# A change to a kernel

A Trainium2 kernel in raw Bass. Each change is traced through the code before it is run; then its result is given, and at the end why.

## The inputs

From the reference program:

~~~python
kernel_name = 'mk_flamingo_gated_d1_seqx_r4_2591c2'
~~~

The reference program's inputs, by name, type and shape:

~~~text
x: float32 [16, 256, 256]
ctx_1024: float32 [16, 256, 256]
g_xattn: float32 [1]
g_ffn: float32 [1]
L0_xattn_Wq: float32 [256, 256]
L0_xattn_bq: float32 [256]
L0_xattn_Wk: float32 [256, 256]
L0_xattn_bk: float32 [256]
L0_xattn_Wv: float32 [256, 256]
L0_xattn_bv: float32 [256]
L0_xattn_Wo: float32 [256, 256]
L0_xattn_bo: float32 [256]
L0_ffn_Wr: float32 [256, 8]
L0_ffn_br: float32 [8]
L0_ffn_W1: float32 [8, 256, 1024]
L0_ffn_b1: float32 [8, 1024]
L0_ffn_W2: float32 [8, 1024, 256]
L0_ffn_b2: float32 [8, 256]
~~~

## The kernel

This version passes the check below. Parts that the changes do not touch are left out, as marked.

~~~python
from contextlib import ExitStack
import concourse.bass as bass
from concourse import mybir
ALU = mybir.AluOpType
ACT = mybir.ActivationFunctionType
AX = mybir.AxisListType
F32 = mybir.dt.float32
F16 = mybir.dt.float16
BF16 = mybir.dt.bfloat16
I32 = mybir.dt.int32
ds = bass.ds
P = 128
EPS = 1e-5
WSCALE = 256.0
HSCALE = 16.0
Q_TERM = [0, 0, 1, 1, 0, 2]
K_TERM = [0, 1, 0, 1, 2, 0]
NTERM = len(Q_TERM)
def flamingo(nc, x, ctx_in, g_xattn, g_ffn, Wq, bq, Wk, bk, Wv, bv, Wo, bo, Wr, br, W1, b1, W2, b2, out):
    NB, L, D = x.shape
    E, _, H = W1.shape
    NH, DH = 16, D // 16
    C = L // P
    M = D // P
    HC = H // P
    T = NB * L
    NI = T // P
    SUB = 2
    TS = SUB * P
    NT = (2 * T + E * (TS - 1)) // TS
    NS = NT * SUB
# ... lines 32 to 36 left out
    with ctx:
        def sem(name):
            return ctx.enter_context(nc.semaphore(name))
# ... lines 40 to 42 left out
        def sb(name, shape, dt, at=None):
            size = 1
            for s in shape[1:]:
                size *= s
            size *= 2 if dt in (F16, BF16) else 4
            size = -(-size // 32) * 32
            where = cursor if at is None else at
            t = nc.alloc_sbuf_tensor_at(name, shape, dt, offset=where[0])
            where[0] += size
            return t
# ... lines 53 to 56 left out
        ident = sb("ident", [P, P], F32)
# ... lines 58 to 61 left out
        gate1 = sb("gate1", [P, NI], F32)
        gate2 = sb("gate2", [P, NI], F32)
        tanh_x = sb("tanh_x", [P, 1], F32)
        tanh_f = sb("tanh_f", [P, 1], F32)
        slot_token = sb("slot_token", [P, NS], I32)
        slot_dest = sb("slot_dest", [P, NS], I32)
        tile_expert = sb("tile_expert", [1, NT], I32)
        W_KEPT = 6
        wall_at = cursor[0]
        wall = sb("wall", [P, E, 2, 2, M * H], F16)
        over = [cursor[0] - (E - W_KEPT) * 2 * 2 * M * H * 2]
        late = [cursor[0]]
        A = over
# ... lines 75 to 86 left out
        wq = sb("wq", [P, M, D], F32, A)
        wk = sb("wk", [P, M, D], F32, A)
        wv = sb("wv", [P, M, D], F32, A)
        assert A[0] >= late[0]
        wo = sb("wo", [P, M, D], F32, A)
        wr = sb("wr", [P, M, E], F32, A)
        out_bias = sb("out_bias", [P, D], F32, A)
        bo_b = sb("bo_b", [P, D], F32, A)
# ... lines 95 to 105 left out
        negmax = sb("negmax", [P, C, NH], F32, A)
# ... lines 107 to 109 left out
        cn = sb("cn", [P, C, D], F32, A)
        cT = sb("cT", [P, M, L], F32, A)
        xres = sb("xres", [P, C, D], F32, A)
        x1b = sb("x1b", [P, C, D], F32, A)
        xn2b = sb("xn2b", [P, C, D], F32, A)
        wst_at = A[0]
        wst = [sb(f"wst{i}", [P, M * H // 2], F32, A) for i in range(2)]
        assert A[0] <= nc.sbuf_usable_end, (A[0], nc.sbuf_usable_end)
        R = late
        b2_b = sb("b2_b", [P, E, D], F32, R)
        x1_all = sb("x1_all", [P, NI, D], F32, R)
        B0 = [R[0]]
        iota_e = sb("iota_e", [P, E], F32, B0)
        iota_b = sb("iota_b", [P, P], F32, B0)
        iota_h = sb("iota_h", [P, P], F16, B0)
        unused_row = sb("unused_row", [P, NS], F32, B0)
        tok_val = sb("tok_val", [P, NI], F32, B0)
        tok_neg = sb("tok_neg", [P, NI], F32, B0)
        t3 = sb("t3", [P, NI, E], F32, B0)
        oh1 = sb("oh1", [P, NI, E], F32, B0)
        oh2 = sb("oh2", [P, NI, E], F32, B0)
        picked = sb("picked", [P, NI, E], BF16, B0)
        masked = sb("masked", [P, NI, E], F32, B0)
        totals = sb("totals", [P, E, NI], F32, B0)
        before = sb("before", [P, E, NI], F32, B0)
        onesf = sb("onesf", [P, E * NI], F32, B0)
        best1 = sb("best1", [P, NI], F32, B0)
        best2 = sb("best2", [P, NI], F32, B0)
        index = sb("index", [P, NI], F32, B0)
        gexp = sb("gexp", [P, NI], F32, B0)
        e_end = sb("e_end", [P, E + 1], F32, B0)
        e_cnt = sb("e_cnt", [P, E], F32, B0)
        e_int = sb("e_int", [P, E], I32, B0)
        e_tiles = sb("e_tiles", [P, E], F32, B0)
        t_end = sb("t_end", [P, E + 1], F32, B0)
        e_off = sb("e_off", [P, E], F32, B0)
        slot = sb("slot", [P, 2, NI], F32, B0)
        slot_i = sb("slot_i", [P, 2, NI], I32, B0)
        slot_t = sb("slot_t", [P, 2, NI], I32, B0)
        slot_col = sb("slot_col", [P, 2, NI], F32, B0)
        slot_row = sb("slot_row", [P, 2, NI], F32, B0)
        NHOT = 16
        hot_row = sb("hot_row", [P, NHOT, P], F16, B0)
        hot_col = sb("hot_col", [P, NHOT, NS], F16, B0)
        tval = sb("tval", [P, 2, NS], F32, B0)
        tsum = sb("tsum", [P, NS], F32, B0)
# ... lines 156 to 161 stand in the diff
        dest_idx = [sb(f"dest_idx{i}", [P, SUB], I32, C0) for i in range(2)]
        xg = [sb(f"xg{i}", [P, SUB, D], F32, C0) for i in range(2)]
        xh = [sb(f"xh{i}", [P, M, TS], F16, C0) for i in range(2)]
        xl = [sb(f"xl{i}", [P, M, TS], F16, C0) for i in range(2)]
        hid = [sb(f"hid{i}", [P, HC // 2, TS], F32, C0) for i in range(2)]
        hh = [sb(f"hh{i}", [P, HC, TS], F16, C0) for i in range(2)]
        hl = [sb(f"hl{i}", [P, HC, TS], F16, C0) for i in range(2)]
        yb = [sb(f"yb{i}", [P, SUB, D], F32, C0) for i in range(2)]
        assert C0[0] <= nc.sbuf_usable_end, C0[0]
        D0 = [wall_at]
        DT = 4
        y1b = [sb(f"y1b{i}", [P, DT, D], F32, D0) for i in range(NI // DT)]
        y2b = [sb(f"y2b{i}", [P, DT, D], F32, D0) for i in range(NI // DT)]
        assert D0[0] <= over_at, D0[0]
        banks = ctx.enter_context(nc.psum_tensor("banks", [P, 8, 512], F32))
        def bank(i):
            return banks[:, i, :]
# ... lines 179 to 206 left out
        av_mm, av_evac = sem("av_mm"), sem("av_evac")
        tok_done, cn_ready = sem("tok_done"), sem("cn_ready")
        cT_done, cT_evac, o_done = sem("cT_done"), sem("cT_evac"), sem("o_done")
        xb_ready, x1_ready, xn2_ready = sem("xb_ready"), sem("x1_ready"), sem("xn2_ready")
        x1_stored, xn2_stored = sem("x1_stored"), sem("xn2_stored")
# ... lines 212 to 223 stand in the diff
        picked_ready, rank_done = sem("picked_ready"), sem("rank_done")
        hot_ready, hot_used, lists_ready = sem("hot_ready"), sem("hot_used"), sem("lists_ready")
        idx_ready, dest_ready = sem("idx_ready"), sem("dest_ready")
        xg_full = [sem(f"xg_full{i}") for i in range(2)]
        gT_done, xh_ready, xl_ready = sem("gT_done"), sem("xh_ready"), sem("xl_ready")
# ... lines 229 to 236 left out
        def hold(eng, s, v):
            eng.wait_ge(s, v)
            if not isinstance(v, int):
                eng.sem_inc(passed, 1)
        def wait(eng, s, v):
            if isinstance(v, int) and v <= 0:
                return
            hold(eng, s, v) if eng.engine in HOLDS else eng.wait_ge(s, v)
# ... lines 245 to 252 left out
        assert NB // 2 - 2 == W_KEPT
        def tiles(eng, step, extra, chain=None, per_step=0):
            laps = (NT - 1) // 2 - 1
# ... lines 256 to 264 left out
            for j in range(2 * laps, NT + extra):
                step(j, j // 2, j % 2)
        def there(j, ahead=0):
            return not isinstance(j, int) or 0 <= j + ahead < NT
        def weight_at(e, w, part, a, b):
            return wall[:, ds(e, 1), w, part, a:b].rearrange("p e n -> p (e n)")
        LATE = [(e, w, half) for e in range(W_KEPT, E) for w in range(2) for half in range(2)]
        HALF = M * H // 2
        def weight_rows(e, w, half):
            if w == 0:
                return W1[e, half * P:(half + 1) * P, :]
            return W2[e, half * H // 2:(half + 1) * H // 2, :].rearrange("(c p) n -> p c n", p=P)
        def stage_view(buf, w):
            return buf[:, :] if w == 0 else buf[:, :].rearrange("p (c n) -> p c n", n=D)
        block = ctx.enter_context(nc.Block())
        @block.sync
        def _(sp):
# ... lines 282 to 286 left out
            def store_part(n, par, name):
                src, cut_, stored, full = (kparts, k_split, k_stored, ks_full) if name == "k" else (qparts, q_split, q_stored, qs_full)
                wait(sp, full, 16 * NTERM * (n - 1))
                hold(sp, cut_, n + 1)
                sp.dma_start(part_d[name][par].rearrange("s (m p) t -> p s m t", p=P), src[:]).then_inc(stored, 16)
            def load_part(n, par, name):
                terms, stored, dst, full = (K_TERM, k_stored, ks, ks_full) if name == "k" else (Q_TERM, q_stored, qs, qs_full)
# ... lines 294 to 311 left out
            for dst, w in ((wq, Wq), (wk, Wk), (wv, Wv), (wo, Wo), (wr, Wr)):
                sp.dma_start(dst[:], w.rearrange("(m p) n -> p m n", p=P)).then_inc(consts, 16)
            for i, b in enumerate((bq, bk, bv)):
                sp.dma_start(oT[E * HC + i * M:E * HC + (i + 1) * M, 0, 0:P], b.rearrange("(m p) -> m p", p=P)).then_inc(consts, 16)
            sp.dma_start(bo_b[:], bo.partition_broadcast(P)).then_inc(consts, 16)
            sp.dma_start(br_b[:], br.partition_broadcast(P)).then_inc(consts, 16)
            sp.dma_start(oT[0:E * HC, 0, 0:P], b1.rearrange("e (c p) -> (e c) p", p=P)).then_inc(consts, 16)
# ... lines 319 to 322 left out
            def body(t, par, weights, ahead):
# ... lines 324 to 330 left out
                if weights:
                    for w in range(2):
                        e = t - 1
                        wait(sp, w_lo[w], 2 * (t - 1) + par)
# ... lines 335 to 338 left out
                        sp.dma_start(stage_view(wst[w], w), src).then_inc(w_full[w], 16)
# ... lines 340 to 356 left out
            for i, (e, w, half) in enumerate(LATE):
# ... lines 358 to 360 left out
                if i == 1:
                    results(NB - 1)
                    hold(sp, lg_evac, NB)
                    hold(sp, x1_stored, 16 * NB)
                    hold(sp, xn2_stored, 16 * NB)
                    sp.dma_start(b2_b[:].rearrange("p e d -> p (e d)"), b2.rearrange("e d -> (e d)").partition_broadcast(P)).then_inc(b2_full, 16)
                if i >= 2:
                    hold(sp, late_lo, i - 1)
                sp.dma_start(stage_view(wst[i % 2], w), weight_rows(e, w, half)).then_inc(late_full[i % 2], 16)
            sp.dma_start(x1_all[:], x1_d.rearrange("(i p) d -> p i d", p=P)).then_inc(x1_full, 16)
            hold(sp, y_sent[0], 16 * SUB * ((NT + 1) // 2))
            hold(sp, y_sent[1], 16 * SUB * (NT // 2))
# ... lines 373 to 375 left out
            hold(sp, out_sent, 16 * (NI // DT))
        @block.gpsimd
        def _(pool):
            chain = [0, 0]
            def link(ins):
                chain[0] += 1
                ins.then_inc(pool_chain, 1)
                hold(pool, pool_chain, chain[0] + chain[1])
# ... lines 384 to 386 left out
            nc.gpsimd.memset(ident[:], 0.0)
# ... lines 388 to 390 left out
            hold(pool, pool_const, 1)
            for i in range(2):
                nc.gpsimd.memset(vaug[i][:, :, :, DH:DH + 1], 1.0)
            nc.gpsimd.affine_select(out=ident[:], in_=ident[:], compare_op=ALU.not_equal, fill=1.0, base=0,
# ... lines 395 to 397 left out
            def cut(src, dst):
                link(nc.gpsimd.tensor_tensor(rest[:], src[:], dst[:, 0], ALU.subtract))
                link(nc.gpsimd.tensor_copy(dst[:, 1], rest[:]))
                return nc.gpsimd.tensor_tensor(dst[:, 2], rest[:], dst[:, 1], ALU.subtract)
            def inverse_root(n, which):
                hold(pool, var_ready[which], n + 1)
                nc.gpsimd.tensor_tensor(rstd[which][:], var_eps[which][:], minus_half[:], ALU.pow).then_inc(rstd_ready[which], 1)
            def cut_k(n):
                hold(pool, k_evac, n + 1)
                wait(pool, q_split, n)
                cut(yk, kparts).then_inc(k_split, 1)
            def cut_q(n):
                hold(pool, q_evac, n + 1)
                hold(pool, k_split, n + 1)
                cut(yq, qparts).then_inc(q_split, 1)
            def residual(n):
                hold(pool, xres_full, 16 * (n + 1))
                if isinstance(n, int) and n == 0:
                    hold(pool, obias_ready, 1)
                nc.gpsimd.tensor_tensor(xres[:], xres[:], out_bias[:].unsqueeze(1).broadcast_to([P, C, D]),
                                        ALU.add).then_inc(xb_ready, 1)
            hold(pool, pool_ready, 1)
            inverse_root(0, 0)
            inverse_root(1, 0)
            cut_k(0)
            cut_q(0)
            def body(t, par, weights, ahead):
                n = 2 * t + par
                post = not isinstance(n, int) or n > 0
                if ahead:
                    cut_k(n + 1)
                if post:
# ... lines 430 to 436 stand in the diff
            PER_BODY = 4
            body(0, 0, False, 2)
            body(0, 1, False, 2)
            with pool.Fori(1, NB // 2 - 1) as t:
                chain[1] = (t - 1) * (2 * PER_BODY)
# ... lines 442 to 444 left out
                assert chain[0] == was + 2 * PER_BODY
# ... lines 446 to 449 left out
            inverse_root(NB - 1, 1)
            hold(pool, lg_evac, NB)
            hold(pool, x1_stored, 16 * NB)
            hold(pool, xn2_stored, 16 * NB)
            nc.gpsimd.iota(iota_e[:], [[1, E]], base=-E, channel_multiplier=0, allow_small_or_imprecise_dtypes=True)
            nc.gpsimd.iota(iota_b[:], [[1, P]], base=0, channel_multiplier=0, allow_small_or_imprecise_dtypes=True)
            nc.gpsimd.iota(iota_h[:], [[1, P]], base=0, channel_multiplier=0, allow_small_or_imprecise_dtypes=True)
            nc.gpsimd.iota(unused_row[:], [[P, NS]], base=2 * T - T // 2, channel_multiplier=1, allow_small_or_imprecise_dtypes=True)
# ... lines 458 to 464 stand in the diff
                hold(pool, idx_ready, j + 1)
                wait(pool, gT_done, j - 1)
                for s in range(SUB):
                    nc.gpsimd.indirect_dma_start(xg[par][:, s, :], None, xn2_d,
                                                 bass.IndirectOffsetOnAxis(gather_idx[par][:, s:s + 1], 0)).then_inc(xg_full[par], 16)
            def destinations(j, lap, par):
                wait(pool, y_sent[par], 16 * SUB * lap)
                nc.gpsimd.tensor_copy(dest_idx[par][:], slot_dest[:, ds(j * SUB, SUB)]).then_inc(dest_ready, 1)
                hold(pool, dest_ready, j + 1)
            def scatter(j, par, s):
                hold(pool, y_ready, SUB * j + s + 1)
                nc.gpsimd.indirect_dma_start(y_d, bass.IndirectOffsetOnAxis(dest_idx[par][:, s:s + 1], 0),
# ... lines 477 to 482 stand in the diff
                if there(j, -2):
                    scatter(j - 2, i, 1)
                if there(j, -1):
                    destinations(j - 1, t + (i - 1) // 2, 1 - i)
# ... lines 487 to 489 left out
        def _(act):
            act.dma_start(tanh_x[:], g_xattn.partition_broadcast(P)).then_inc(tanh_ready, 16)
            act.dma_start(tanh_f[:], g_ffn.partition_broadcast(P)).then_inc(tanh_ready, 16)
            act.wait_ge(tanh_ready, 32)
            nc.scalar.activation(tanh_x[:], tanh_x[:], ACT.Tanh).then_inc(tanh_ready, 1)
            nc.scalar.activation(tanh_f[:], tanh_f[:], ACT.Tanh).then_inc(tanh_ready, 1)
            act.wait_ge(b1t_done, 1)
            nc.scalar.activation(bias_col[:].rearrange("p i m -> p (i m)"), banks[:, 7, E * HC:E * HC + 3 * M], ACT.Copy).then_inc(biases_ready, 1)
            nc.scalar.activation(b1_col[:], banks[:, 7, 0:E * HC], ACT.Copy, scale=HSCALE).then_inc(biases_ready, 1)
            act.wait_ge(biases_ready, 1)
            act.wait_ge(pool_ready, 1)
            for m in range(M):
                ins = nc.scalar.activation(probs[0][:, m, 0:P], ident[:], ACT.Identity, bias=bias_col[:, 2, m:m + 1], scale=0.0)
            ins.then_inc(bvcol_ready, 1)
            def norm_T(n):
                act.wait_ge(xT_done, n + 1)
                wait(act, q_done, n)
                nc.scalar.activation(xnT[:].rearrange("p m t -> p (m t)"), bank(1), ACT.Copy).then_inc(xT_evac, 1)
            def context_T(n):
                act.wait_ge(ctxT_done, n + 1)
                wait(act, v_done, n)
                nc.scalar.activation(ctxT[:].rearrange("p m t -> p (m t)"), bank(0), ACT.Copy).then_inc(ctxT_evac, 1)
            def biased(n, which, src, done, split, stored, dst, parts_, evac):
# ... lines 513 to 515 left out
                for m in range(M):
                    nc.scalar.activation(dst[:, m, :], banks[:, src, m * L:(m + 1) * L], ACT.Identity,
                                         bias=bias_col[:, which, m:m + 1])
                for m in range(M):
                    ins = nc.scalar.activation(parts_[:, 0, m, :], banks[:, src, m * L:(m + 1) * L], ACT.Identity,
                                               bias=bias_col[:, which, m:m + 1])
                ins.then_inc(evac, 1)
            def values(n, par):
                act.wait_ge(v_done, n + 1)
                wait(act, av_mm, 8 * (n - 1))
                for c in range(C):
                    ins = nc.scalar.activation(vaug[par][:, c, :, 0:DH], banks[:, 2, c * D:(c + 1) * D].rearrange("p (h d) -> p h d", d=DH), ACT.Copy)
# ... lines 528 to 532 left out
            def attended_T(n):
                act.wait_ge(cT_done, n + 1)
                wait(act, lg_done, n)
                nc.scalar.activation(cT[:].rearrange("p m t -> p (m t)"), bank(3), ACT.Copy).then_inc(cT_evac, 1)
            def norm2_T(n):
                act.wait_ge(x2T_done, n + 1)
                act.wait_ge(o_done, n + 1)
                nc.scalar.activation(cT[:].rearrange("p m t -> p (m t)"), bank(0), ACT.Copy).then_inc(x2T_evac, 1)
# ... lines 541 to 544 left out
            norm_T(1)
            def body(t, par, weights, ahead):
                n = 2 * t + par
                post = not isinstance(n, int) or n > 0
                def high(w):
# ... lines 550 to 555 stand in the diff
                    attended_T(n - 1)
                if weights:
                    high(0)
                    high(1)
                for v in range(8):
                    act.wait_ge(st_done, 8 * n + v + 1)
                    wait(act, av_mm, 8 * n + v - 1)
                    nc.scalar.activation(probs[v % 2][:].rearrange("p h t -> p (h t)"),
                                         banks[:, 2 + 2 * (v % 2):4 + 2 * (v % 2), :].rearrange("p b t -> p (b t)"),
                                         ACT.Exp, scale=float(DH) ** -0.5).then_inc(exp_done, 1)
                    if ahead == 2 and v == 1:
                        context_T(n + 2)
                    if ahead == 2 and v == 4:
                        norm_T(n + 2)
                    if post and v == 5:
                        norm2_T(n - 1)
            bodies(act, body)
            def late_high(i):
                e, w, half = LATE[i]
# ... lines 575 to 580 stand in the diff
            for i in range(1, 2):
                late_high(i)
            act.wait_ge(diff_ready, 1)
            nc.scalar.activation(gexp[:], gexp[:], ACT.Exp).then_inc(gexp_ready, 1)
            for i in range(2, len(LATE)):
                late_high(i)
            act.wait_ge(lists_ready, 3)
            def high_x(j, par):
                act.wait_ge(gT_done, j + 1)
                wait(act, h_done, 4 * (j - 1))
                nc.scalar.activation(xh[par][:].rearrange("p m t -> p (m t)"), bank(4 + par), ACT.Copy,
                                     scale=WSCALE).then_inc(xh_ready, 1)
            def relu(j, e, b):
                half = b // 2
                if b % 2 == 0:
                    wait(act, hl_ready, 2 * (j - 1) + half + 1)
                act.wait_ge(h_done, 4 * j + b + 1)
                for c in (2 * b, 2 * b + 1):
                    ins = nc.scalar.activation(hid[half][:, c % (HC // 2), :], banks[:, b, c % 2 * TS:(c % 2 + 1) * TS],
                                               ACT.Relu, bias=b1_col[:, ds(e * HC + c, 1)], scale=HSCALE / WSCALE / WSCALE)
                ins.then_inc(hid_ready, 1)
            def step(j, t, i):
                if there(j, 1):
                    e = act.value_load(tile_expert[0:1, ds(j + 1, 1)], min_val=0, max_val=E - 1)
# ... lines 605 to 613 left out
            e = act.value_load(tile_expert[0:1, 0:1], min_val=0, max_val=E - 1)
# ... lines 615 to 621 left out
        def _(dve):
            chain = [0, 0]
            def link(ins):
                chain[0] += 1
                ins.then_inc(dve_chain, 1)
                dve.wait_ge(dve_chain, chain[0] + chain[1])
# ... lines 628 to 630 left out
            link(nc.vector.tensor_tensor(out_bias[:], banks[:, 6, 0:D], bo_b[:], ALU.add))
            nc.vector.tensor_scalar(out_bias[:], out_bias[:], tanh_x[:], None, ALU.mult).then_inc(obias_ready, 1)
            def variance(src, which):
# ... lines 634 to 637 left out
                hold(dve, dve_chain, chain[0] + chain[1])
# ... lines 639 to 641 left out
                nc.vector.tensor_scalar(var_eps[which][:], mean_var[which][:, :, 1], EPS, None, ALU.add).then_inc(var_ready[which], 1)
            def normalize(n, src, dst, which, ready):
                dve.wait_ge(rstd_ready[which], n + 1)
                for c in range(C):
                    nc.vector.tensor_scalar(dst[:, c, :], src[:, c, :], mean_var[which][:, c, 0:1], rstd[which][:, c:c + 1],
                                            ALU.subtract, ALU.mult).then_inc(ready, 1)
# ... lines 648 to 653 left out
            def attended(n, c):
                dve.wait_ge(tok_done, 2 * n + c + 1)
                rows = bank(4 + c).rearrange("p (h w) -> p h w", w=32)
                link(nc.vector.reciprocal(recip[c][:].unsqueeze(2), rows[:, :, DH:DH + 1]))
                if c == 0:
                    wait(dve, cT_done, n)
                nc.vector.tensor_tensor(cn[:, c, :].rearrange("p (h d) -> p h d", d=DH), rows[:, :, 0:DH],
                                        recip[c][:].unsqueeze(2).broadcast_to([P, NH, DH]), ALU.mult).then_inc(cn_ready, 1)
            def residual(n):
# ... lines 663 to 665 left out
                for c in range(C):
                    nc.vector.scalar_tensor_tensor(out=x1b[:, c, :], in0=banks[:, 4, c * D:(c + 1) * D], scalar=tanh_x[:],
                                                   in1=xres[:, c, :], op0=ALU.mult, op1=ALU.add).then_inc(x1_ready, 1)
# ... lines 669 to 675 left out
            def router(n):
                dve.wait_ge(lg_done, n + 1)
                nc.vector.tensor_tensor(logits[:, ds(n * C, C), :], banks[:, 1, 0:C * E].rearrange("p (c e) -> p c e", e=E),
                                        br_b[:].unsqueeze(1).broadcast_to([P, C, E]), ALU.add).then_inc(lg_evac, 1)
            def reduce(n, u):
                hp, c = u // 2, u % 2
                dve.wait_ge(mx_done, 16 * n + u + 1)
                if u % 8 == 0:
                    wait(dve, nm_done, 2 * n - 1 + u // 8)
                nc.vector.tensor_reduce(negmax[:, c, 2 * hp:2 * hp + 2], bank(u % 2).rearrange("p (h k) -> p h k", k=L),
                                        AX.X, ALU.max, negate=True).then_inc(mx_red, 1)
            def max_row(n, s):
# ... lines 688 to 705 stand in the diff
                        attended(n - 1, u - 5)
                    if u == 10:
                        max_row(n, 0)
                    if post and u == 13:
                        residual(n - 1)
                max_row(n, 1)
                if ahead == 2:
# ... lines 713 to 715 left out
                for g in range(4):
                    dve.wait_ge(av_mm, 8 * n + 2 * g + 2)
                    if g == 0:
                        wait(dve, tok_done, 2 * n)
                    nc.vector.tensor_copy(oT[:, g, :], banks[:, 6 + g % 2, 0:L]).then_inc(av_evac, 1)
                    if ahead == 2 and g == 0:
# ... lines 722 to 729 stand in the diff
            body(0, 0, False, 2)
            body(0, 1, False, 2)
            with dve.Fori(1, NB // 2 - 1) as t:
                chain[1] = (t - 1) * (2 * PER_BODY)
                was = chain[0]
                body(t, 0, True, 2)
                body(t, 1, True, 2)
                assert chain[0] == was + 2 * PER_BODY, (chain, was)
# ... lines 738 to 742 left out
            residual(NB - 1)
            norm2_stats(NB - 1)
            norm2(NB - 1)
            router(NB - 1)
            dve.wait_ge(iota_ready, 1)
# ... lines 748 to 758 stand in the diff
            def choose(values, best, onehot):
                link(nc.vector.tensor_reduce(best[:], values[:], AX.X, ALU.max))
                link(nc.vector.tensor_tensor(t3[:], values[:], over_e(best[:]), ALU.is_equal))
                link(nc.vector.tensor_tensor(t3[:], t3[:], iota_ie, ALU.mult))
                link(nc.vector.tensor_reduce(index[:], t3[:], AX.X, ALU.min))
                link(nc.vector.tensor_tensor(onehot[:], iota_ie, over_e(index[:]), ALU.is_equal))
            choose(logits, best1, oh1)
            link(nc.vector.scalar_tensor_tensor(out=masked[:], in0=oh1[:], scalar=-BIG, in1=logits[:], op0=ALU.mult, op1=ALU.add))
            choose(masked, best2, oh2)
            nc.vector.tensor_tensor(picked[:], oh1[:], oh2[:], ALU.add).then_inc(picked_ready, 1)
            nc.vector.tensor_tensor(gexp[:], best2[:], best1[:], ALU.subtract).then_inc(diff_ready, 1)
# ... lines 770 to 773 left out
            link(nc.vector.tensor_tensor_scan(bef, onesf[:], tot, 0.0, ALU.mult, ALU.add))
            link(nc.vector.memset(e_end[:, 0:1], 0.0))
            link(nc.vector.tensor_copy(e_end[:, 1:E + 1], before[:, :, NI - 1]))
            link(nc.vector.tensor_tensor(bef, bef, tot, ALU.subtract))
            link(nc.vector.tensor_tensor(e_cnt[:], e_end[:, 1:E + 1], e_end[:, 0:E], ALU.subtract))
            link(nc.vector.tensor_scalar(e_int[:], e_cnt[:], float(TS - 1), None, ALU.add))
            link(nc.vector.tensor_scalar(e_int[:], e_int[:], TS.bit_length() - 1, None, ALU.arith_shift_right))
            link(nc.vector.tensor_copy(e_tiles[:], e_int[:]))
            link(nc.vector.memset(t_end[:, 0:1], 0.0))
            link(nc.vector.tensor_tensor_scan(t_end[:, 1:E + 1], onesf[:, 0:E], e_tiles[:], 0.0, ALU.mult, ALU.add))
            link(nc.vector.scalar_tensor_tensor(out=e_off[:], in0=t_end[:, 0:E], scalar=float(TS), in1=e_end[:, 0:E],
                                                op0=ALU.mult, op1=ALU.subtract))
            link(nc.vector.tensor_tensor(t3[:], before[:].rearrange("p e i -> p i e"),
                                         e_off[:].unsqueeze(1).broadcast_to([P, NI, E]), ALU.add))
            link(nc.vector.tensor_tensor(t3[:], bank(0)[:, 0:NI * E].rearrange("p (i e) -> p i e", e=E), t3[:], ALU.add))
            for k, oh in enumerate((oh1, oh2)):
                link(nc.vector.tensor_tensor(oh[:], oh[:], t3[:], ALU.mult))
                link(nc.vector.tensor_reduce(slot[:, k, :], oh[:], AX.X, ALU.add))
# ... lines 792 to 796 left out
            link(nc.vector.tensor_scalar(tok_neg[:], tok_val[:], 0.0, None, ALU.is_ge))
            link(nc.vector.tensor_tensor(tok_val[:], tok_val[:], tok_neg[:], ALU.add))
            for n in range(2 * NI):
                k, i = n // NI, n % NI
                if n >= NHOT:
                    dve.wait_ge(hot_used, n - NHOT + 1)
# ... lines 803 to 819 stand in the diff
            link(nc.vector.tensor_scalar(tflag[:], tsum[:], 0.0, None, ALU.is_gt))
# ... lines 821 to 830 stand in the diff
                dve.wait_ge(xh_ready, j + 1)
                nc.vector.scalar_tensor_tensor(out=xl[par][:].rearrange("p m t -> p (m t)"), in0=bank(4 + par), scalar=WSCALE,
                                               in1=xh[par][:].rearrange("p m t -> p (m t)"), op0=ALU.mult,
                                               op1=ALU.subtract).then_inc(xl_ready, 1)
            def cut_hidden(j, par, half):
                dve.wait_ge(hid_ready, 4 * j + 2 * (half + 1))
                if half == 0:
                    wait(dve, y_done, SUB * (j - 1))
                cs = slice(half * (HC // 2), (half + 1) * (HC // 2))
                nc.vector.tensor_copy(hh[par][:, cs, :], hid[half][:]).then_inc(hh_ready, 1)
                dve.wait_ge(hh_ready, 2 * j + half + 1)
                nc.vector.tensor_tensor(hl[par][:, cs, :], hid[half][:], hh[par][:, cs, :], ALU.subtract).then_inc(hl_ready, 1)
            def result(j, lap, par, s, e):
                dve.wait_ge(y_done, SUB * j + s + 1)
                if s == 0:
                    wait(dve, y_sent[par], 16 * SUB * lap)
                link(nc.vector.scalar_tensor_tensor(out=yb[par][:, s, :], in0=banks[:, 6 + s, 0:D], scalar=1.0 / HSCALE / WSCALE,
                                                    in1=b2_b[:, ds(e, 1), :].rearrange("p e d -> p (e d)"), op0=ALU.mult, op1=ALU.add))
                nc.vector.scalar_tensor_tensor(out=yb[par][:, s, :], in0=banks[:, 6 + s, D:2 * D], scalar=1.0 / HSCALE / WSCALE,
                                               in1=yb[par][:, s, :], op0=ALU.mult, op1=ALU.add).then_inc(y_ready, 1)
            low_x(0, 0)
            low_x(1, 1)
            for half in range(2):
                cut_hidden(0, 0, half)
            def step(j, t, i):
                if there(j, -1):
                    e = dve.value_load(tile_expert[0:1, ds(j - 1, 1)], min_val=0, max_val=E - 1)
# ... lines 858 to 862 left out
                if there(j, 1):
                    for half in range(2):
                        cut_hidden(j + 1, 1 - i, half)
            tiles(dve, step, 1, chain, SUB)
            dve.wait_ge(x1_full, 16)
            for i in range(NI // DT):
                dve.wait_ge(y_back[i], 32)
                for k in range(DT):
                    n = i * DT + k
                    ins = nc.vector.scalar_tensor_tensor(out=y1b[i][:, k, :], in0=y1b[i][:, k, :], scalar=gate1[:, n:n + 1],
                                                         in1=x1_all[:, n, :], op0=ALU.mult, op1=ALU.add)
                link(ins)
                for k in range(DT):
                    n = i * DT + k
                    ins = nc.vector.scalar_tensor_tensor(out=y1b[i][:, k, :], in0=y2b[i][:, k, :], scalar=gate2[:, n:n + 1],
                                                         in1=y1b[i][:, k, :], op0=ALU.mult, op1=ALU.add)
                ins.then_inc(out_ready, 1)
        @block.tensor
        def _(pe):
            pe.wait_ge(pool_ready, 1)
            pe.wait_ge(consts, 16 * N_CONST)
            NV = E * HC + 3 * M
            nc.tensor.transpose(banks[:, 7, 0:NV], oT[0:NV, 0, 0:P], ident[0:NV, 0:NV]).then_inc(b1t_done, 1)
            pe.wait_ge(bvcol_ready, 1)
            for m in range(M):
                ins = nc.tensor.matmul(banks[:, 6, 0:D], probs[0][:, m, 0:P], wo[:, m, :], start=(m == 0), stop=(m == M - 1))
            ins.then_inc(bvwo_done, 1)
            def turn(src, dst_bank, done):
                for c in range(C):
                    for m in range(M):
                        ins = nc.tensor.transpose(banks[:, dst_bank, m * L + c * P:m * L + (c + 1) * P], src[:, c, m * P:(m + 1) * P], ident[:])
# ... lines 894 to 904 left out
            def project_T(w, src, dst_bank, m):
                for k in range(M):
                    ins = nc.tensor.matmul(banks[:, dst_bank, m * L:(m + 1) * L], w[:, k, m * P:(m + 1) * P], src[:, k, :],
# ... lines 908 to 931 left out
            def v(n, c):
                if c == 0:
                    wait(pe, exp_done, 8 * (n - 2) + 7)
                for m in range(M):
                    ins = nc.tensor.matmul(banks[:, 2, c * D:(c + 1) * D], ctxT[:, m, c * P:(c + 1) * P], wv[:, m, :],
# ... lines 937 to 939 left out
            def scores_max(n, par, u):
# ... lines 941 to 955 left out
                for i in range(2):
                    h = 2 * hp + i
                    ins = nc.tensor.matmul(banks[:, u % 2, i * L:(i + 1) * L], qs[par][0:KR, h, c * P:(c + 1) * P], ks[par][0:KR, h, :],
                                           start=True, stop=True)
                ins.then_inc(mx_done, 1)
            def turn_max(n, s, nxt):
                pe.wait_ge(mx_red, 16 * n + 8 * (s + 1))
                if s == 0:
                    if nxt:
                        pe.wait_ge(k_evac, n + 2)
                    else:
                        pe.wait_ge(av_evac, 4 * n)
# ... lines 968 to 974 stand in the diff
                if v_ in (0, 4):
                    pe.wait_ge(row_full[v_ // 4], 16 * (n + 1))
                if v_ == 0 and nxt:
                    pe.wait_ge(v_evac, n + 2)
# ... lines 979 to 984 left out
                for j in range(4):
                    h = 4 * g + j
                    ins = nc.tensor.matmul(banks[:, 2 + 2 * (v_ % 2) + j // 2, (j % 2) * L:(j % 2 + 1) * L],
                                           ks[par][0:KR + 1, h, c * P:(c + 1) * P], qs[par][0:KR + 1, h, :], start=True, stop=True)
                ins.then_inc(st_done, 1)
            def attend(n, par, v_, nxt):
# ... lines 991 to 1000 left out
                for j in range(4):
                    ins = nc.tensor.matmul(banks[32 * j:32 * j + 32, 6 + g % 2, 0:L], vaug[par][:, c, 4 * g + j, :],
                                           probs[v_ % 2][:, j, :], start=(c == 0), stop=(c == C - 1))
                ins.then_inc(av_mm, 1)
            def turn_out(n, c):
                pe.wait_ge(av_evac, 4 * (n + 1))
                pe.wait_ge(exp_done, 8 * (n + 1))
                for g in range(4):
                    ins = nc.tensor.transpose(banks[:, 4 + c, g * P:(g + 1) * P], oT[:, g, c * P:(c + 1) * P], ident[:])
# ... lines 1010 to 1013 left out
            def output(n, c):
                if c == 0:
                    pe.wait_ge(cT_evac, n + 1)
                for m in range(M):
                    ins = nc.tensor.matmul(banks[:, 4, c * D:(c + 1) * D], cT[:, m, c * P:(c + 1) * P], wo[:, m, :],
# ... lines 1019 to 1021 left out
            def norm2_T(n, ahead):
                pe.wait_ge(xn2_ready, 2 * (n + 1))
                if ahead == 2:
                    pe.wait_ge(ctxT_evac, n + 4)
                turn(xn2b, 0, x2T_done)
            def router(n, ahead):
                pe.wait_ge(x2T_evac, n + 1)
                if ahead == 2:
                    pe.wait_ge(xT_evac, n + 4)
                for c in range(C):
                    for m in range(M):
                        ins = nc.tensor.matmul(banks[:, 1, c * E:(c + 1) * E], cT[:, m, c * P:(c + 1) * P], wr[:, m, :],
# ... lines 1034 to 1045 left out
            def body(t, par, weights, ahead):
                n = 2 * t + par
                post = not isinstance(n, int) or n > 0
                for u in range(16):
                    scores_max(n, par, u)
                    if ahead:
                        if u < 2:
                            k(n + 1, u)
                        elif u < 4:
                            q(n + 1, u - 2)
                        elif u in (6, 7):
                            v(n + 1, u - 6)
                    if post:
                        if u in (4, 5):
                            turn_out(n - 1, u - 4)
                        elif u == 8:
                            attended_T(n - 1)
                        elif u in (11, 12):
                            output(n - 1, u - 11)
                    if u == 9:
                        turn_max(n, 0, ahead > 0)
                    if u in (13, 15):
                        scores(n, par, (u - 13) // 2, ahead > 0, post)
                turn_max(n, 1, ahead > 0)
                for v_ in range(8):
                    if v_ >= 2:
                        scores(n, par, v_, ahead > 0, post)
                    if v_ >= 1:
                        attend(n, par, v_ - 1, ahead > 0)
                    if ahead == 2 and v_ == 1:
                        context_T(n + 2, t + 1, par)
                    if ahead == 2 and v_ == 4:
                        norm_T(n + 2)
                    if post and v_ == 5:
                        norm2_T(n - 1, ahead)
                    if post and v_ == 7:
                        router(n - 1, ahead)
                attend(n, par, 7, ahead > 0)
# ... lines 1084 to 1092 left out
            flat = picked[:].rearrange("p i e -> p (i e)")
            nc.tensor.matmul(banks[:, 0, 0:NI * E], tri[:], flat, start=True, stop=True)
            nc.tensor.matmul(banks[:, 1, 0:NI * E], ones[:], flat, start=True, stop=True).then_inc(rank_done, 1)
            for n in range(2 * NI):
                kk, i = n // NI, n % NI
# ... lines 1098 to 1105 stand in the diff
                for s in range(SUB):
                    for m in range(M):
                        ins = nc.tensor.transpose(banks[:, 4 + par, m * TS + s * P:m * TS + (s + 1) * P], xg[par][:, s, m * P:(m + 1) * P], ident[:])
                ins.then_inc(gT_done, 1)
            def first(j, par, e, c):
# ... lines 1111 to 1114 left out
                dst = banks[:, c // 2, c % 2 * TS:(c % 2 + 1) * TS]
                for m in range(M):
                    a = m * H + c * P
                    hi, lo = weight_at(e, 0, 0, a, a + P), weight_at(e, 0, 1, a, a + P)
                    nc.tensor.matmul(dst, hi, xh[par][:, m, :], start=(m == 0), stop=False)
                    nc.tensor.matmul(dst, hi, xl[par][:, m, :], start=False, stop=False)
                    ins = nc.tensor.matmul(dst, lo, xh[par][:, m, :], start=False, stop=(m == M - 1))
                if c % 2 == 1:
                    ins.then_inc(h_done, 1)
            def second(j, par, e, s, c):
                if c == 0:
                    pe.wait_ge(hl_ready, 2 * (j + 1))
                    wait(pe, y_ready, SUB * (j - 1) + s + 1)
                both = wall[:, ds(e, 1), 1, 0:2, c * D:(c + 1) * D].rearrange("p e s n -> p (e s) n")
                mm = [(banks[:, 6 + s, 0:2 * D], hh[par], both), (banks[:, 6 + s, 0:D], hl[par], both[:, 0, :])]
                for k, (dst, h_, w_) in enumerate(mm if c == 0 else mm[::-1]):
                    ins = nc.tensor.matmul(dst, h_[:, c, s * P:(s + 1) * P], w_, start=(c == 0 and k == 0), stop=(c == HC - 1 and k == 1))
                if c == HC - 1:
# ... lines 1133 to 1138 stand in the diff
            def step(j, t, i):
                if there(j, 1):
                    e1 = pe.value_load(tile_expert[0:1, ds(j + 1, 1)], min_val=0, max_val=E - 1)
                if there(j, -1):
                    e2 = pe.value_load(tile_expert[0:1, ds(j - 1, 1)], min_val=0, max_val=E - 1)
                for c in range(HC):
                    if there(j, 1):
                        first(j + 1, 1 - i, e1, c)
                    if there(j, -1):
                        for k in range(SUB):
                            n = SUB * c + k
                            second(j - 1, 1 - i, e2, n // HC, n % HC)
                    if there(j, 2) and c == HC // 2:
# ... lines 1152 to 1169 left out
~~~

## The check

Each version is built for the chip and then run in the instruction-level simulator with its race detector on. The run must end, and the outputs must be finite and agree with the reference within bounds. A version can fail by a data race, a semaphore race, a deadlock, NaN or inf, wrong values, a read of memory that it has not written, or a refusal by the build. The simulator fills memory that was never written with NaN and refuses most reads of bytes that still belong to an earlier tile.

## Change 1, to the kernel above

~~~diff
--- before.py
+++ after.py
@@ -156,6 +156,7 @@
         tflag = sb("tflag", [P, NS], F32, B0)
         tfull = sb("tfull", [P, NS], F32, B0)
         te3 = sb("te3", [1, NT, E], F32, B0)
+        te_sum = sb("te_sum", [1, NT], F32, B0)
         assert B0[0] <= wst_at, (B0[0], wst_at)
         C0 = [R[0]]
         gather_idx = [sb(f"gather_idx{i}", [P, SUB], I32, C0) for i in range(2)]
@@ -212,12 +213,12 @@
         x2T_done, x2T_evac = sem("x2T_done"), sem("x2T_evac")
         lg_done, lg_evac = sem("lg_done"), sem("lg_evac")
         w_full = [sem(f"w_full{i}") for i in range(2)]
-        w_hi = sem("w_hi")
+        w_hi, w_scaled = sem("w_hi"), sem("w_scaled")
         w_lo = [sem(f"w_lo{i}") for i in range(2)]
         dve_chain = sem("dve_chain")
         pool_chain = sem("pool_chain")
         late_full = [sem(f"late_full{i}") for i in range(2)]
-        late_hi, late_lo = sem("late_hi"), sem("late_lo")
+        late_hi, late_scaled, late_lo = sem("late_hi"), sem("late_scaled"), sem("late_lo")
         b2_full, x1_full = sem("b2_full"), sem("x1_full")
         iota_ready = sem("iota_ready")
         diff_ready, gexp_ready = sem("diff_ready"), sem("gexp_ready")
@@ -430,7 +431,14 @@
                     residual(n - 1)
                 if ahead:
                     cut_q(n + 1)
-                if ahead == 2:
+                if weights:
+                    for w in range(2):
+                        hold(pool, w_scaled, 2 * (2 * (t - 1) + par) + w + 1)
+                        nc.gpsimd.tensor_tensor(weight_at(t - 1, w, 1, par * HALF, (par + 1) * HALF), wst[w][:],
+                                                weight_at(t - 1, w, 0, par * HALF, (par + 1) * HALF), ALU.subtract).then_inc(w_lo[w], 1)
+                        if w == 0 and ahead == 2:
+                            inverse_root(n + 2, 0)
+                elif ahead == 2:
                     inverse_root(n + 2, 0)
                 if post:
                     inverse_root(n - 1, 1)
@@ -458,7 +466,11 @@
             nc.gpsimd.memset(onesf[:], 1.0)
             nc.gpsimd.iota(tok_val[:], [[P, NI]], base=-T // 2, channel_multiplier=1,
                            allow_small_or_imprecise_dtypes=True).then_inc(iota_ready, 1)
-            hold(pool, lists_ready, 3)
+            for i, (e, w, half) in enumerate(LATE):
+                hold(pool, late_scaled, i + 1)
+                nc.gpsimd.tensor_tensor(wall[:, e, w, 1, half * HALF:(half + 1) * HALF], wst[i % 2][:],
+                                        wall[:, e, w, 0, half * HALF:(half + 1) * HALF], ALU.subtract).then_inc(late_lo, 1)
+            hold(pool, lists_ready, 1)
             def gather(j, lap, par):
                 wait(pool, xg_full[par], 16 * SUB * lap)
                 nc.gpsimd.tensor_copy(gather_idx[par][:], slot_token[:, ds(j * SUB, SUB)]).then_inc(idx_ready, 1)
@@ -477,6 +489,7 @@
                                              yb[par][:, s, :], None).then_inc(y_sent[par], 16)
             gather(0, 0, 0)
             gather(1, 0, 1)
+            hold(pool, lists_ready, 3)
             def step(j, t, i):
                 if there(j, 2):
                     gather(j + 2, t + 1, i)
@@ -550,6 +563,8 @@
                     act.wait_ge(w_full[w], 16 * (2 * (t - 1) + par + 1))
                     nc.scalar.activation(weight_at(t - 1, w, 0, par * HALF, (par + 1) * HALF), wst[w][:], ACT.Copy,
                                          scale=WSCALE).then_inc(w_hi, 1)
+                    act.wait_ge(w_hi, 2 * (2 * (t - 1) + par) + w + 1)
+                    nc.scalar.activation(wst[w][:], wst[w][:], ACT.Copy, scale=WSCALE).then_inc(w_scaled, 1)
                 if ahead:
                     prep(n + 1, 1 - par)
                 if post:
@@ -575,6 +590,8 @@
                 act.wait_ge(late_full[i % 2], 16 * (i // 2 + 1))
                 nc.scalar.activation(wall[:, e, w, 0, half * HALF:(half + 1) * HALF], wst[i % 2][:], ACT.Copy,
                                      scale=WSCALE).then_inc(late_hi, 1)
+                act.wait_ge(late_hi, i + 1)
+                nc.scalar.activation(wst[i % 2][:], wst[i % 2][:], ACT.Copy, scale=WSCALE).then_inc(late_scaled, 1)
             late_high(0)
             attended_T(NB - 1)
             norm2_T(NB - 1)
@@ -688,18 +705,12 @@
                 dve.wait_ge(nm_done, 2 * n + s + 1)
                 wait(dve, row_full[s], 16 * n)
                 nc.vector.tensor_copy(negmax_row[s][:], banks[0:8, 7, 0:L]).then_inc(nm_evac, 1)
-            def low(dst, stage, hi):
-                return nc.vector.scalar_tensor_tensor(out=dst, in0=stage[:], scalar=WSCALE, in1=hi, op0=ALU.mult, op1=ALU.subtract)
             for n in range(2):
                 norm1_stats(n, 0, n)
                 norm1(n, n)
             def body(t, par, weights, ahead):
                 n = 2 * t + par
                 post = not isinstance(n, int) or n > 0
-                def weight_low(w):
-                    dve.wait_ge(w_hi, 2 * (2 * (t - 1) + par) + w + 1)
-                    low(weight_at(t - 1, w, 1, par * HALF, (par + 1) * HALF), wst[w],
-                        weight_at(t - 1, w, 0, par * HALF, (par + 1) * HALF)).then_inc(w_lo[w], 1)
                 for u in range(16):
                     reduce(n, u)
                     if post and u in (5, 6):
@@ -722,8 +733,6 @@
                         norm1(n + 2, par)
                     if post and g == 0:
                         norm2(n - 1)
-                    if weights and g in (1, 2):
-                        weight_low(g - 1)
                     if post and g == 3:
                         router(n - 1)
             PER_BODY = 2 + 2 + 2
@@ -748,11 +757,6 @@
             dve.wait_ge(lg_evac, NB)
             dve.wait_ge(xn2_stored, 16 * NB)
             dve.wait_ge(x1_stored, 16 * NB)
-            def late_low(i):
-                e, w, half = LATE[i]
-                dve.wait_ge(late_hi, i + 1)
-                low(wall[:, e, w, 1, half * HALF:(half + 1) * HALF], wst[i % 2],
-                    wall[:, e, w, 0, half * HALF:(half + 1) * HALF]).then_inc(late_lo, 1)
             def over_e(a):
                 return a.unsqueeze(2).broadcast_to([P, NI, E])
             iota_ie = iota_e[:].unsqueeze(1).broadcast_to([P, NI, E])
@@ -803,17 +807,6 @@
                 nc.vector.tensor_scalar(hot_row[:, n % NHOT, :], iota_h[:], slot_row[:, k, i:i + 1], None, ALU.is_equal)
                 nc.vector.tensor_scalar(hot_col[:, n % NHOT, :], iota_h[:, 0:NS], slot_col[:, k, i:i + 1], tok_val[:, i:i + 1],
                                         ALU.is_equal, ALU.mult).then_inc(hot_ready, 1)
-                if n % 8 == 7:
-                    late_low(n // 8)
-            dve.wait_ge(gexp_ready, 1)
-            link(nc.vector.tensor_scalar(index[:], gexp[:], 1.0, None, ALU.add))
-            link(nc.vector.reciprocal(index[:], index[:]))
-            link(nc.vector.tensor_scalar(gate1[:], index[:], tanh_f[:], None, ALU.mult))
-            link(nc.vector.tensor_tensor(gate2[:], gate1[:], gexp[:], ALU.mult))
-            link(nc.vector.tensor_tensor(te3[:], iota_b[0:1, 0:NT].unsqueeze(2).broadcast_to([1, NT, E]),
-                                         t_end[0:1, 1:E + 1].unsqueeze(1).broadcast_to([1, NT, E]), ALU.is_ge))
-            link(nc.vector.tensor_reduce(tsum[0:1, 0:NT], te3[:], AX.X, ALU.add))
-            nc.vector.tensor_scalar(tile_expert[:], tsum[0:1, 0:NT], float(E - 1), None, ALU.min).then_inc(lists_ready, 1)
             dve.wait_ge(hot_used, 2 * NI)
             link(nc.vector.tensor_copy(tval[:], banks[:, 2, 0:2 * NS].rearrange("p (k j) -> p k j", k=2)))
             link(nc.vector.tensor_tensor(tsum[:], tval[:, 0, :], tval[:, 1, :], ALU.add))
@@ -821,10 +814,19 @@
             link(nc.vector.tensor_tensor(tfull[:], tsum[:], tflag[:], ALU.subtract))
             link(nc.vector.tensor_scalar(tfull[:], tfull[:], float(T // 2), None, ALU.add))
             nc.vector.tensor_copy(slot_token[:], tfull[:]).then_inc(lists_ready, 1)
+            link(nc.vector.tensor_tensor(te3[:], iota_b[0:1, 0:NT].unsqueeze(2).broadcast_to([1, NT, E]),
+                                         t_end[0:1, 1:E + 1].unsqueeze(1).broadcast_to([1, NT, E]), ALU.is_ge))
+            link(nc.vector.tensor_reduce(te_sum[:], te3[:], AX.X, ALU.add))
+            nc.vector.tensor_scalar(tile_expert[:], te_sum[:], float(E - 1), None, ALU.min).then_inc(lists_ready, 1)
             link(nc.vector.tensor_scalar(tflag[:], tval[:, 1, :], 0.0, float(T), ALU.not_equal, ALU.mult))
             link(nc.vector.tensor_tensor(tfull[:], tfull[:], tflag[:], ALU.add))
             link(nc.vector.scalar_tensor_tensor(out=tflag[:], in0=tsum[:], scalar=0.0, in1=unused_row[:], op0=ALU.is_equal, op1=ALU.mult))
             nc.vector.tensor_tensor(slot_dest[:], tfull[:], tflag[:], ALU.add).then_inc(lists_ready, 1)
+            dve.wait_ge(gexp_ready, 1)
+            link(nc.vector.tensor_scalar(index[:], gexp[:], 1.0, None, ALU.add))
+            link(nc.vector.reciprocal(index[:], index[:]))
+            link(nc.vector.tensor_scalar(gate1[:], index[:], tanh_f[:], None, ALU.mult))
+            link(nc.vector.tensor_tensor(gate2[:], gate1[:], gexp[:], ALU.mult))
             dve.wait_ge(lists_ready, 3)
             dve.wait_ge(b2_full, 16)
             def low_x(j, par):
@@ -968,7 +970,7 @@
                 else:
                     pe.wait_ge(nm_evac, 2 * n + 1)
                 for c in range(C):
-                    ins = nc.tensor.matmul(banks[0:8, 7, c * P:(c + 1) * P], negmax[:, c, 8 * s:8 * s + 8], ident[:], start=True, stop=True)
+                    ins = nc.tensor.transpose(banks[0:8, 7, c * P:(c + 1) * P], negmax[:, c, 8 * s:8 * s + 8], ident[:])
                 ins.then_inc(nm_done, 1)
             def scores(n, par, v_, nxt, post):
                 g, c = v_ // 2, v_ % 2
@@ -1098,8 +1100,6 @@
                 pe.wait_ge(hot_ready, n + 1)
                 nc.tensor.matmul(banks[:, 2, kk * NS:(kk + 1) * NS], hot_row[:, n % NHOT, :], hot_col[:, n % NHOT, :],
                                  start=(i == 0), stop=(i == NI - 1)).then_inc(hot_used, 1)
-            pe.wait_ge(lists_ready, 3)
-            pe.wait_ge(late_lo, len(LATE))
             def gathered_T(j, lap, par):
                 pe.wait_ge(xg_full[par], 16 * SUB * (lap + 1))
                 wait(pe, xl_ready, j - 1)
@@ -1133,6 +1133,8 @@
                     ins.then_inc(y_done, 1)
             gathered_T(0, 0, 0)
             gathered_T(1, 0, 1)
+            pe.wait_ge(lists_ready, 2)
+            pe.wait_ge(late_lo, len(LATE))
             e = pe.value_load(tile_expert[0:1, 0:1], min_val=0, max_val=E - 1)
             for c in range(HC):
                 first(0, 0, e, c)
~~~

### Trace

1. Hunks in order.
 - `te_sum` [1, NT] F32 is added to B0.
 - `w_scaled` and `late_scaled` are added.
 - Pool's body gains two `tensor_tensor` subtracts that write the wall low parts and increment `w_lo`; `inverse_root(n + 2, 0)` moves between them.
 - Pool gains a loop over LATE, and its hold before the gathers drops from `lists_ready` 3 to 1. A hold of 3 follows `gather(0, 0, 0)` and `gather(1, 0, 1)`.
 - ACT's `high` and `late_high` each gain a self-wait and an in-place scale of `wst`.
 - DVE loses `low`, `weight_low` and `late_low`. The gate block moves after `slot_dest`, and the `tile_expert` block moves after `slot_token`, with `te_sum` replacing `tsum`.
 - PE's `negmax` matmul against `ident` becomes a transpose into bank 7.
 - PE's waits on `lists_ready` and `late_lo` move after two `gathered_T` calls, and the first becomes 2.

2. Sizes. `NB // 2 - 2 == W_KEPT` gives NB = 16. `turn` writes M*L columns of one 512-column bank, and `project_T` agrees. `banks[:, 2, c * D:...]` for C = 2 fits with D = 256, L = 256, M = 2, C = 2. T = 4096, NI = 32, TS = 256. The removed `n % 8 == 7` fired 8 times over 2*NI = 64 trips, and `late_lo` reaches len(LATE) = 4*(E-6), so E = 8. NT = (8192 + 8*255)//256 = 39, NS = 78.

3. `te_sum`: 39*4 = 156, padded to 160 bytes. Does `assert B0[0] <= wst_at` still hold? The total depends on A lines that are left out, so it cannot be formed; the growth is small.

4. In-loop weights. Does each reader of `wst` have its writer finished? At t=1, par=0, w=0: ACT waits `w_full[0]` 16, writes hi and increments `w_hi` to 1, waits `w_hi` 1, scales `wst[0]`, increments `w_scaled` to 1. Pool holds `w_scaled` at 2*0+0+1 = 1 and subtracts; `w_lo[0]` becomes 1. For w=1 the values are 2 and 2. At t=3, par=1: 2*5+0+1 = 11, after five earlier bodies of two. At t=6, par=1, w=1: 2*11+1+1 = 24, the last increment. SP's reload keeps `wait(sp, w_lo[w], 2 * (t - 1) + par)`, now met by Pool, whose read came last. Both the WAR and the RAW on `wst` are closed by `act.wait_ge(w_hi, ...)` and `hold(pool, w_scaled, ...)`.

5. Can Pool and ACT block each other in that body? Pool's hold comes after `cut_k(n+1)`, `residual(n-1)` and `cut_q(n+1)`. ACT reaches `high` after `prep(n + 1, ...)` and `attended_T(n - 1)`, which among the printed lines need nothing from Pool later than those. The interior of `prep` is left out. The subtracts are not linked, so `chain[0] == was + 2 * PER_BODY` keeps 4 per body. Operands are SBUF only, so GpSimd may take them; `cut` already mixes F32 and a narrower type there.

6. LATE. i=0: ACT raises `late_scaled` to 1, Pool raises `late_lo` to 1. SP's load for i=2 holds `late_lo` 1; the load for i=7 holds 6. ACT's `diff_ready` wait needs DVE, which needs `iota_ready`, and Pool issues that before its LATE loop. So there is no cycle. The low parts overlay A buffers; Pool has held `lg_evac` NB, `x1_stored` and `xn2_stored` before writing.

7. PE transpose: `negmax` [128, 8] with `ident` [128, 128] gives [8, 128] in F32 at partition 0 of bank 7. The same shape and waits apply, and against `ident` both forms give `negmax` transposed in F32, so the value is the same.

8. DVE's removed waits: `late_hi` went with the moved reads; `gexp_ready` still precedes the gate block. `te_sum` is written by a linked reduce before `tile_expert` reads it, and `tsum` keeps its sum for the `is_equal` against zero. The order of increments is now `slot_token` 1, `tile_expert` 2, `slot_dest` 3, all from DVE. PE's wait of 2 covers the `value_load` of `tile_expert`.

9. Pool's early gathers: does `lists_ready` 1 cover what they overwrite? `B0 = [R[0]]` and `C0 = [R[0]]` start at the same address, since only `b2_b` and `x1_all` advance R, both before B0. Offsets from there in B0: `iota_e` 0–32, `iota_b` 32–544, `iota_h` 544–800, `unused_row` 800–1120 (312 padded to 320), `tok_val` 1120–1248, `tok_neg` 1248–1376, `t3` from 1376. In C0: `gather_idx0` 0–32, `gather_idx1` 32–64, `dest_idx` 64–128, `xg0` 128–2176, `xg1` 2176–4224.

10. After `slot_token` raises `lists_ready` to 1, DVE still reads `iota_b[0:1, 0:NT]` for `te3`, bytes 32–188 of partition 0. Later it reads `in1=unused_row[:]`, bytes 800–1112 of every partition, for `slot_dest`. Pool meanwhile passes `hold(pool, lists_ready, 1)`. `gather(1, 0, 1)` writes `gather_idx[1]` over bytes 32–64. The gather of j=0 sends its DMA into `xg[0]`, over bytes 128–2176, the whole of `unused_row` included.

11. Does anything else order them? `wait(pool, xg_full[par], 0)` returns at once. `hold(pool, idx_ready, j + 1)` orders Pool's copy with its own DMA only. The `hold(pool, lists_ready, 3)` comes after both gathers. DVE waits for nothing from Pool between `slot_token` and `slot_dest`, only `dve_chain`. The Trainium skill says engines are independent and that unsynchronised access to the same memory is a hazard. So the write of `gather_idx[1]` against the `te3` read, and the `xg[0]` DMA against the `unused_row` read, have no order on any schedule. In the old code the hold of 3 closed both.

12. Could Pool's late loop run long enough to hide it? `late_lo` work may delay the gathers in time, but DVE's reads post nothing that Pool waits on before it writes; the happens-before edge is still absent.

13. Ranking: the unordered overlap of C0 and B0 is certain from the printed lines. If the timing went badly, `tile_expert` or `slot_dest` would also be wrong, but the detector should report the accesses first. The space assert is a small residual risk. The forecast is a data race between Pool's first gathers and DVE's remaining reads of `iota_b` and `unused_row`.

Verdict before the run: it fails with a data race (chance of passing: 5 in 100).

### Result

The version failed with a data race.

~~~text
RaceCondition: Single-core race (core 0)
WRITE(xg0_155) without proper synchronization with prior op READ(iota_b_115) which is DVE instruction #863, but this WRITE is only synchronized with DVE instructions through #862. The current op is SDMA packets on SWDGE queue 0 (qPoolDynamic) engines 0,1,2,3,4,5,6,7,8,9,10,11,12,13,14,15 (#0 on engine 0).
Prior Instruction I-3344 : DVE TensorTensor out=[dt.float32@te3_149_set:[[312, 1], [1, 312]]] in=[dt.float32@iota_b_115_set:[[128, 1], [1, 39], [0, 8]], dt.float32@t_end_136_set+1:[[9, 1], [0, 39], [1, 8]]] op=AluOpType.is_ge  update:S[dve_chain]++1
Current Instruction I-881 :  PL DMACopy out=[dt.float32@xg0_155_set:[[512, 128], [1, 256]]] in=[dt.float32@xn2_rows_set:[[256, 4096], [1, 256]], dt.int32@gather_idx0_151_set:[[2, 128], [1, 1]], R[Pool_last_index_879]] queue=qPoolDynamic mode=Copy oob_is_err=True cce_op=AluOpType.bypass single_packet=False ant_dge_precooked=False  update:S[xg_full0]+=16
~~~

## Trying a fix

Steps 10 and 11 found this overlap. The message pairs `xg0`'s DMA with DVE #863, the `te3` read of `iota_b`; Pool's hold covers DVE only through #862. Both `iota_b` and `unused_row` need addresses beyond byte 4224, where `xg1` ends; restoring the hold would undo the early gathers.

~~~diff
--- before.py
+++ after.py
@@ -121,7 +121,5 @@
         B0 = [R[0]]
         iota_e = sb("iota_e", [P, E], F32, B0)
-        iota_b = sb("iota_b", [P, P], F32, B0)
         iota_h = sb("iota_h", [P, P], F16, B0)
-        unused_row = sb("unused_row", [P, NS], F32, B0)
         tok_val = sb("tok_val", [P, NI], F32, B0)
         tok_neg = sb("tok_neg", [P, NI], F32, B0)
@@ -133,4 +131,6 @@
         totals = sb("totals", [P, E, NI], F32, B0)
         before = sb("before", [P, E, NI], F32, B0)
+        iota_b = sb("iota_b", [P, P], F32, B0)
+        unused_row = sb("unused_row", [P, NS], F32, B0)
         onesf = sb("onesf", [P, E * NI], F32, B0)
         best1 = sb("best1", [P, NI], F32, B0)
~~~

`iota_b` moves to bytes 7200–7712 and `unused_row` to 7712–8032, past both gathers; only DVE's own later `xl` writes land there. `onesf` and everything after it keep their offsets, so the space total is unchanged. Buffers shifted below 4224 have their last reads before `slot_token`. The gate block's `index` and `gexp` lie under `hid[0]`, whose write likely follows `xl_ready`. An order hidden in a left-out line remains the main risk. Chance of passing: 88 in 100.

The patched version passed the check.

The run confirms that with `iota_b` and `unused_row` at bytes 7200–8032 the check passes; it was not run on a chip. The patch cures the fault: the early gathers keep their hold of 1 and gain no order, and nothing of the change is given up. "need addresses beyond byte 4224" is too strong, since moving `gather_idx` and `xg` would also serve. That `hid[0]` follows `xl_ready` was a guess at left-out lines.

## Why change 1 failed

A write has to be ordered after every earlier read of the same bytes by another engine; the detector's message reports a write that was not, and a wait for a count covers only what is ordered before the increments that it counts.

In the passing kernel `hold(pool, lists_ready, 3)` stood before the gathers. `slot_dest`, the third increment, came after both late reads.

A run on the chip could give wrong results: the Trainium skill's architecture overview calls unsynchronised access to the same memory a real hazard, and a late `unused_row` read would corrupt `slot_dest`.

The trace in hindsight. The forecast was right. Steps 9 to 11 decided it, and they hold: the shared start of `B0` and `C0`, and a hold that covers the first of three increments. The reported pair follows from step 9's offsets and step 10's read at bytes 32–188, though step 11 names two other pairs. The patched version removes both of those pairs as well. The message confirms NT = 39, E = 8, T = 4096 and D = 256 through its access patterns. Step 5 left the interior of `prep` open and step 3 could not form the space total; the build went through, and the patched version passed.

To carry over. When a hold is lowered so that a buffer is filled earlier, compute the byte ranges of every buffer that may share bytes with it, whatever its start address, and check each read or write of those bytes that the increments now waited for do not cover.
